# Reordering of the per-batch attention schedule on TensorE, ScalarE and VectorE, with the layer-norm root steps moved to the end of the batch

A Trainium2 kernel in raw Bass, reviewed for correctness before it was run.

## The reference

~~~python
import numpy as np
import jax
import jax.numpy as jnp
def _softmax(x, axis=-1):
    return jax.nn.softmax(x, axis=axis)
def _gelu(x):
    return jax.nn.gelu(x, approximate=True)
def _silu(x):
    return jax.nn.silu(x)
def _sigmoid(x):
    return jax.nn.sigmoid(x)
def _layernorm(x, axis=-1, eps=1e-05):
    m = jnp.mean(x, axis=axis, keepdims=True)
    v = jnp.var(x, axis=axis, keepdims=True)
    return (x - m) / jnp.sqrt(v + eps)
def _scatter_add(tgt, idx, src, axis=0):
    return tgt.at[idx].add(src)
def _segment_sum(src, seg, n):
    return jax.ops.segment_sum(src, seg, n)
kernel_name = 'mk_adj_ffn_d1_adj_r2_1f863c'
def setup_inputs(seed: int=0):
    np.random.seed(seed)
    _w = jnp.asarray
    def _rec_inputs():
        import jax
        import jax.numpy as jnp
        _gk = jax.random.key(seed)
        x = -0.0002928 + 1 * jax.random.normal(jax.random.fold_in(_gk, 1), (32, 256, 256), jnp.float32)
        _a = jax.random.bernoulli(jax.random.fold_in(_gk, 2), 0.0625, (256, 256))
        adj = _a.astype(jnp.int32)
        return (x, adj)
    x, adj = _rec_inputs()
    def _L0_gnn_setup():
        import jax, jax.numpy as jnp
        import numpy as np
        D_MODEL = 256
        NUM_HEADS = 8
        D_HEAD = D_MODEL // NUM_HEADS
        B, N = (4, 1024)
        key = jax.random.key(seed)
        ks = jax.random.split(key, 10)
        s = 1.0 / np.sqrt(D_MODEL)
        inp = {'h': jax.random.normal(ks[0], (B, N, D_MODEL), dtype=jnp.float32), 'adj': jax.random.randint(ks[1], (N, N), 0, 2, dtype=jnp.int32), 'Wq': jax.random.uniform(ks[2], (D_MODEL, D_MODEL), jnp.float32, -s, s), 'bq': jax.random.uniform(ks[3], (D_MODEL,), jnp.float32, -s, s), 'Wk': jax.random.uniform(ks[4], (D_MODEL, D_MODEL), jnp.float32, -s, s), 'bk': jax.random.uniform(ks[5], (D_MODEL,), jnp.float32, -s, s), 'Wv': jax.random.uniform(ks[6], (D_MODEL, D_MODEL), jnp.float32, -s, s), 'bv': jax.random.uniform(ks[7], (D_MODEL,), jnp.float32, -s, s), 'Wo': jax.random.uniform(ks[8], (D_MODEL, D_MODEL), jnp.float32, -s, s), 'bo': jax.random.uniform(ks[9], (D_MODEL,), jnp.float32, -s, s)}
        return inp
    _L0_gnn_all = _L0_gnn_setup()
    _L0_gnn_in = {k: v for k, v in _L0_gnn_all.items() if k in ('Wq', 'bq', 'Wk', 'bk', 'Wv', 'bv', 'Wo', 'bo')}
    del _L0_gnn_all
    def _L0_ffn_setup():
        import jax, jax.numpy as jnp
        import numpy as np
        NEXPERTS = 16
        key = jax.random.key(seed)
        k1, k2, k3, k4 = jax.random.split(key, 4)
        B, S, D = (4, 1024, 256)
        E, Sets, F = (16, 4, 32)
        scale = 0.02
        return {'x': jax.random.normal(k1, (B, S, D), dtype=jnp.float32), 'controller': jax.random.normal(k2, (D, E, Sets), dtype=jnp.float32) * scale, 'f1': jax.random.normal(k3, (D, E, Sets, F), dtype=jnp.float32) * scale, 'f2': jax.random.normal(k4, (E, Sets, F, D), dtype=jnp.float32) * scale}
    _L0_ffn_all = _L0_ffn_setup()
    _L0_ffn_in = {k: v for k, v in _L0_ffn_all.items() if k in ('controller', 'f1', 'f2')}
    del _L0_ffn_all
    return {'x': x, 'adj': adj, 'L0_gnn_Wq': _L0_gnn_in['Wq'], 'L0_gnn_bq': _L0_gnn_in['bq'], 'L0_gnn_Wk': _L0_gnn_in['Wk'], 'L0_gnn_bk': _L0_gnn_in['bk'], 'L0_gnn_Wv': _L0_gnn_in['Wv'], 'L0_gnn_bv': _L0_gnn_in['bv'], 'L0_gnn_Wo': _L0_gnn_in['Wo'], 'L0_gnn_bo': _L0_gnn_in['bo'], 'L0_ffn_controller': _L0_ffn_in['controller'], 'L0_ffn_f1': _L0_ffn_in['f1'], 'L0_ffn_f2': _L0_ffn_in['f2']}
def reference(x, adj, L0_gnn_Wq, L0_gnn_bq, L0_gnn_Wk, L0_gnn_bk, L0_gnn_Wv, L0_gnn_bv, L0_gnn_Wo, L0_gnn_bo, L0_ffn_controller, L0_ffn_f1, L0_ffn_f2):
    import jax
    import jax.numpy as jnp
    def _L0_gnn_ref(h, adj, Wq, bq, Wk, bk, Wv, bv, Wo, bo):
        import jax, jax.numpy as jnp
        import numpy as np
        D_MODEL = 256
        NUM_HEADS = 8
        D_HEAD = D_MODEL // NUM_HEADS
        B, N = (4, 1024)
        b, n, _ = h.shape
        def split_heads(x):
            return x.reshape(b, n, NUM_HEADS, D_HEAD).transpose(0, 2, 1, 3)
        q = split_heads(h @ Wq.T + bq)
        k = split_heads(h @ Wk.T + bk)
        v = split_heads(h @ Wv.T + bv)
        scale = 1.0 / np.sqrt(D_HEAD)
        scores = jnp.einsum('bhqd,bhkd->bhqk', q, k) * scale
        mask = (adj == 0)[None, None, :, :]
        scores = jnp.where(mask, -jnp.inf, scores)
        attn = jax.nn.softmax(scores, axis=-1)
        out = jnp.einsum('bhqk,bhkd->bhqd', attn, v)
        out = out.transpose(0, 2, 1, 3).reshape(b, n, D_MODEL)
        return out @ Wo.T + bo
    def _L0_ffn_ref(x, controller, f1, f2):
        import jax, jax.numpy as jnp
        import numpy as np
        NEXPERTS = 16
        B, S, D = x.shape
        t = NEXPERTS
        grouped = x.reshape(B, S // t, t, D)
        cont_logits = jnp.einsum('bgtd,des->bgtes', grouped, controller)
        tie = jnp.linspace(0.0, 1e-06, t, dtype=x.dtype).reshape(t, 1, 1)
        cont_logits = cont_logits + tie
        cont_perm = (cont_logits == jnp.max(cont_logits, axis=-3, keepdims=True)).astype(x.dtype)
        intermediate = jnp.einsum('bgtd,desf->bgtesf', grouped, f1)
        inner = jnp.einsum('bgtesf,bgtes->bgesf', intermediate, cont_perm)
        inner = jax.nn.relu(inner)
        inter2 = jnp.einsum('bgesf,esfd->bgesd', inner, f2)
        result = jnp.einsum('bgesd,bgtes->bgtd', inter2, cont_perm)
        return result.reshape(B, S, D)
    x = x + _L0_gnn_ref(_layernorm(x, axis=-1), adj, L0_gnn_Wq, L0_gnn_bq, L0_gnn_Wk, L0_gnn_bk, L0_gnn_Wv, L0_gnn_bv, L0_gnn_Wo, L0_gnn_bo)
    x = x + _L0_ffn_ref(_layernorm(x, axis=-1), L0_ffn_controller, L0_ffn_f1, L0_ffn_f2)
    return x
_drawn_inputs = setup_inputs
def setup_inputs(seed=0):
    import zlib
    import numpy as np
    out = dict(_drawn_inputs(seed))
    spreads = {}
    factors = {'L0_gnn_bq': 28.886, 'L0_gnn_bk': 64.0, 'L0_gnn_bv': 2.804}
    for name, (base, spread) in spreads.items():
        noise = np.random.default_rng([zlib.crc32(name.encode()), seed]).standard_normal(out[name].shape)
        drawn = base * np.exp(spread * noise) if base else spread * noise
        out[name] = jnp.asarray(drawn.astype(out[name].dtype))
    for name, factor in factors.items():
        out[name] = (out[name] * factor).astype(out[name].dtype)
    return out
~~~

## The kernel before

This version passed the check below.

Parts that the change does not touch are left out, as marked.

~~~python
from contextlib import ExitStack
import numpy as np
import concourse.bass as bass
from concourse import mybir
F32 = mybir.dt.float32
F32R = mybir.dt.float32r
BF16 = mybir.dt.bfloat16
I32 = mybir.dt.int32
ALU = mybir.AluOpType
ACT = mybir.ActivationFunctionType
AX = mybir.AxisListType
P = 128
HEADS = 8
EPS = 1e-5
MASKED = 3.0e38
HIGHEST = 3.4e38
T = 16
def gnn_moe_kernel(nc, x, adj, Wq, bq, Wk, bk, Wv, bv, Wo, bo, controller, f1, f2, out):
    B, N, D = x.shape
    DH = D // HEADS
    KT = D // P
    QT = N // P
    G = HEADS * DH // P
    HPG = P // DH
    PAIRS = HEADS // 2
    SCALE = float(1.0 / np.sqrt(DH))
    TILES = B * N // P
    ES = controller.shape[1] * controller.shape[2]
    F = f1.shape[3]
    CT = 16
    CHUNKS = TILES // CT
    UT = 4
    UNITS = CT // UT
    GPT = P // T
    CG = CT * GPT
    CP = CG // 2
    QUADS = ES // 4
    SLOTS = 5
    NORMS = 4
    REGIONS = 7
    AHEAD = 2
    INNERS = 8
    PAIRS_OF_BANKS = 3
    assert D == 2 * P and N == 2 * P and DH == 32 and ES == 64 and F == 32 and CG == P and B % 4 == 0
    scratch = nc.dram_tensor("scratch", (CHUNKS * CG, ES * D), F32, kind="Internal").ap()
    def by_group(c, q):
        rows = slice(c * CG, c * CG + CG) if isinstance(c, int) else bass.ds(c * CG, CG)
        return scratch[rows, 4 * q * D:4 * (q + 1) * D]
    def by_expert(c, tile):
        first = c * CG + GPT * tile
        rows = slice(first, first + GPT) if isinstance(c, int) else bass.ds(first, GPT)
        return scratch[rows, :].rearrange("(c two) (e d) -> (two e) c d", two=2, d=D)
    xt = x.rearrange("b (t p) d -> p (b t) d", p=P)
    ot = out.rearrange("b (t p) d -> p (b t) d", p=P)
    with ExitStack() as ctx:
        def sb(name, shape, dt=F32):
            return ctx.enter_context(nc.sbuf_tensor(name, shape, dt))
        def sem(name):
            return ctx.enter_context(nc.semaphore(name))
# ... lines 60 to 77 left out
        nmax = sb("nmax", [P, 2, QT, 2])
        sums = sb("sums", [P, HEADS, QT])
        rsum = sb("rsum", [P, HEADS, QT])
        nanv = sb("nanv", [P, 2, QT])
        floor = (nc.sbuf_base + 31) // 32 * 32
# ... lines 83 to 91 left out
        WT = place("WT", [P, 4, KT, D])
# ... lines 93 to 97 left out
        OT = place("OT", [P, G, N])
# ... lines 99 to 106 left out
        XS = place("XS", [P, KT, ES, CG])
        stage = place("stage", [P, SLOTS, 4, D])
        h2, permT = [None] * NORMS, [None] * REGIONS
        h2[3] = place("h2_3", [P, UT, D])
        for r in (6, 2, 5, 4, 3):
# ... lines 112 to 120 left out
        LT = place("LT", [P, UT * P // 2])
        XRlast = nc.alloc_sbuf_tensor_at("XRlast", [P, CT, 4, D], F32, offset=floor)
        XR = stage
        assert max(at[0], attention_end) <= nc.sbuf_usable_end
        banks = ctx.enter_context(nc.psum_tensor("bank", [P, 8, 512], F32))
        bank = [banks[:, i, :] for i in range(8)]
        S = bank[0:3]
        PTb = bank[4:6]
        Ob = bank[6]
        M = (bank[7], bank[3])
# ... lines 131 to 182 left out
        def in_loop(n):
            return not isinstance(n, int)
        def batches(eng, body):
            body(0, 0, False)
# ... lines 187 to 194 left out
        def xtile(i):
            return X1[:, i, :] if isinstance(i, int) else X1[:, bass.ds(i, 1), :].rearrange("p o d -> p (o d)")
        def prev(b):
            return b - 1
        def s_bank(n):
            return S[n % 3]
        def copy_selected(copy, tile, hf):
            first = GPT * tile + 4 * hf
            return copy(XS[:, :, :, first:first + 4].rearrange("p k e (j two) -> p k e j two", two=2),
                        banks[:, 4 + 2 * hf:6 + 2 * hf, 0:2 * P].rearrange("p j (k two e) -> p k e j two", k=KT, two=2))
        def out_bank(s):
# ... lines 206 to 228 left out
        def _(sp):
# ... lines 230 to 233 left out
            def stack_parts(b, par):
                sp.wait_ge(q_saved, b + 1)
                sp.wait_ge(k_saved, b + 1)
                for j in range(HPG):
                    for r in range(4):
                        if not (isinstance(b, int) and b == 0 and j < 2 and r > 1):
                            sp.dma_start(*stack_rows(par, j, r)).then_inc(stacked[par][j // 2], 16)
            for b in range(6):
# ... lines 242 to 295 left out
        def _(pool):
# ... lines 297 to 322 left out
            def batch(b, par, last):
                add_bo(b, par, last)
                if isinstance(b, int) and b == B - 2:
                    pool.wait_ge(early_root, 1)
                    norm_unit(0)
# ... lines 328 to 346 left out
        def _(pe):
# ... lines 348 to 361 left out
            def bias_product():
# ... lines 363 to 365 left out
                last.then_inc(bias_ready, 1)
            def h_transpose(b):
                pe.wait_ge(ln_done, b + 1)
                if in_loop(b) or b > 0:
# ... lines 370 to 375 left out
            def project(w, m, ready):
# ... lines 377 to 380 left out
                last.then_inc(ready, 1)
            def q_project(b):
                pe.wait_ge(hT_saved, b + 1)
                if isinstance(b, int) and b < 3:
                    if in_loop(b) or b > 0:
                        pe.wait_ge(q_saved, b)
# ... lines 387 to 393 left out
            def v_project(b):
# ... lines 395 to 399 left out
                last.then_inc(v_ready, 1)
            def scores(b, par, n):
                pr, t = divmod(n, 2)
                if pr < 2 and t == 0:
                    pe.wait_ge(stacked[par][pr], 128 * (b // 2 + 1) if isinstance(b, int) else (b - par) * 64 + 128)
                before = n - 3 if n > 2 else (-2, -1, -3)[n]
# ... lines 406 to 412 left out
                last.then_inc(s_ready, 1)
            def p_transpose(b, h):
                pr = h // 2
                if h % 2 == 0:
# ... lines 417 to 438 left out
            def r_transpose(b, last):
                pe.wait_ge(rexp_done, b + 1)
                if not last:
                    pe.wait_ge(q_saved, b + 3)
                else:
# ... lines 444 to 450 left out
            def o_project(b):
                pe.wait_ge(onorm_done, b + 1)
                pe.wait_ge(rbc_saved, b + 1)
                for t in range(QT):
                    for g in range(G):
                        last = nc.tensor.matmul(M[1][:, t * D:t * D + D], OT[:, g, t * P:t * P + P], WT[:, 3, g, :],
                                                start=(g == 0), stop=(g == G - 1))
                last.then_inc(wo_ready, 1)
            def unit_transpose(n, ks=(bank[0], bank[1])):
                pe.wait_ge(h2_done, n + 1)
                for k in range(KT):
                    for t in range(UT):
                        last = nc.tensor.transpose(ks[k][:, t * P:t * P + P],
                                                   h2[n % NORMS][:, t, k * P:k * P + P], ident[:, :])
                last.then_inc(h2T_ready, 1)
            def logits(n, into=bank[2]):
                pe.wait_ge(h2T_saved, n + 1)
                if n > 0:
                    pe.wait_ge(perm_saved, n)
                for k in range(KT):
                    for half in range(2):
                        r = slice(64 * half, 64 * half + 64)
                        own = h2T[:, k, :].rearrange("p (c two t) -> p c two t", two=2, t=T)[:, :, half, :]
                        last = nc.tensor.matmul(into[r, 0:UT * P // 2], ctl[:, k, :], own,
                                                start=(k == 0), stop=(k == KT - 1))
                last.then_inc(log_ready, 1)
            def one_hot_transpose(n, into=bank[2]):
                pe.wait_ge(perm_done, n + 1)
                for t in range(UT):
                    last = nc.tensor.transpose(into[:, t * P:t * P + P],
                                               permT[region(n)][:, t * P:t * P + P], ident[:, :])
                last.then_inc(pbt_ready, 1)
            h_transpose(0)
            pe.wait_ge(wt_saved, 4)
            q_project(0)
            k_project(0)
            v_project(0)
            bias_product()
            h_transpose(1)
            pe.wait_ge(bias_done, 1)
            def batch(b, par, last):
                first = isinstance(b, int) and b == 0
                late = isinstance(b, int) and b >= B - 2
                scores(b, par, 0)
                if not first:
                    p_transpose(prev(b), 6)
                    p_transpose(prev(b), 7)
                if last:
                    unit_transpose(0, (M[0], M[1]))
                if not last:
                    k_project(b + 1)
                scores(b, par, 1)
                if not last:
                    q_project(b + 1)
                scores(b, par, 2)
                if last:
                    pe.wait_ge(ctl_in, 16)
                    logits(0, M[0])
                scores(b, par, 3)
                if not last:
                    v_project(b + 1)
                scores(b, par, 4)
                p_transpose(b, 0)
                if not first:
                    r_transpose(prev(b), last)
                p_transpose(b, 1)
                if not first:
                    pv(prev(b), 1 - par, 1)
                if last:
                    one_hot_transpose(0, M[0])
                p_transpose(b, 2)
                scores(b, par, 5)
                p_transpose(b, 3)
                scores(b, par, 6)
                scores(b, par, 7)
                if not first:
                    o_project(prev(b))
                p_transpose(b, 4)
                p_transpose(b, 5)
                if last:
                    pe.wait_ge(perm_saved, 1)
                    pe.wait_ge(res_done, b)
                    unit_transpose(1, (M[0], M[1]))
                pv(b, par, 0)
                if not late:
                    h_transpose(b + 2)
            batches(pe, batch)
            p_transpose(B - 1, 6)
            p_transpose(B - 1, 7)
            logits(1, M[0])
            pv(B - 1, 1, 1)
            r_transpose(B - 1, True)
            o_project(B - 1)
            pe.wait_ge(onorm_done, B)
            pe.wait_ge(perm_done, AHEAD)
            def select(n, t):
                tile = n * UT + t
                if t == 0:
                    pe.wait_ge(perm_saved, n + 1)
                if tile > 0:
                    pe.wait_ge(sel_dve, tile)
                    pe.wait_ge(sel_act, tile)
                if t == 0 and n > 0 and n % UNITS == 0:
                    pe.wait_ge(st_dve, n // UNITS * QUADS)
                    pe.wait_ge(st_act, n // UNITS * QUADS)
                for k in range(KT):
                    for j in range(4):
                        r = slice(32 * j, 32 * j + 32)
                        last = nc.tensor.matmul(bank[4 + j][:, k * P:k * P + P], h2[n % NORMS][r, t, k * P:k * P + P],
                                                permR[r, n % 2, t * P:t * P + P], start=True, stop=True)
                last.then_inc(sel_ready, 1)
            def expand(c, q):
                if q > 1:
                    per, before = relu_half(q - 2)
                    pe.wait_ge((in_act, in_dve)[q % 2], c * per + before + 1)
                for k in range(KT):
                    for j in range(4):
                        last = nc.tensor.matmul(bank[q % 2][32 * j:32 * j + 32, 0:CG],
                                                f1s[:, k, 4 * q + j, :], XS[:, k, 4 * q + j, :],
                                                start=(k == 0), stop=(k == KT - 1))
                last.then_inc(in_ready, 1)
            def contract(c, q):
                n = c * QUADS + q
                per, before = relu_half(q)
                pe.wait_ge((in_act, in_dve)[q % 2], c * per + before + 1)
                if q == 1:
                    if c > 0:
                        pe.wait_ge(fin_done, c * (CT // 2))
                    following = min((c + 1) * UNITS, CHUNKS * UNITS - 1)
                    pe.wait_ge(perm_saved, following + 1)
# ... lines 581 to 652 left out
        def _(act):
# ... lines 654 to 660 left out
            def save_weight(w):
                act.wait_ge(wt_ready, w + 1)
                nc.scalar.mul(WT[:, w, :, :], bank[w][:, :], -SCALE if w == 0 else 1.0).then_inc(wt_saved, 1)
            def save_h2T(n, ks=(bank[0], bank[1])):
                act.wait_ge(h2T_ready, n + 1)
                for k in range(KT):
                    last = nc.scalar.copy(h2T[:, k, :], ks[k][:, :])
                last.then_inc(h2T_saved, 1)
            def save_one_hot(n, src=bank[2]):
                act.wait_ge(pbt_ready, n + 1)
                nc.scalar.copy(permR[:, n % 2, :], src[:, :]).then_inc(perm_saved, 1)
            def save_hT(b):
                act.wait_ge(hT_ready, b + 1)
                nc.scalar.copy(hT[:, :, :], M[0][:, :]).then_inc(hT_saved, 1)
# ... lines 675 to 688 left out
            def save_high(b, par, which, ready, bias, done):
                act.wait_ge(ready, b + 1)
                if which == 1 or isinstance(b, int) and b == 0:
                    for h in range(2):
                        if in_loop(b) or b > 1:
# ... lines 694 to 698 left out
            def save_q(b, par):
                save_high(b, par, 0, q_ready, bqs, q_high)
            def save_k(b, par):
                save_high(b, par, 1, k_ready, bks, k_high)
            def exps(b, n):
                pr, t = divmod(n, 2)
                if n == 0:
                    if in_loop(b) or b > 0:
                        act.wait_ge(rexp_done, b)
                act.wait_ge(max_done, b * 8 + n + 1)
                for h in range(2):
                    last = nc.scalar.activation(Ps[:, pr % 2, t, h, :], Ps[:, pr % 2, t, h, :],
                                                ACT.Exp, bias=nmax[:, pr % 2, t, h:h + 1], scale=-1.0,
                                                accum_out=sums[:, 2 * pr + h, t:t + 1])
                last.then_inc(exp_done, 1)
            def save_pt(b, h):
                act.wait_ge(pt_ready, b * 8 + h + 1)
                if in_loop(b) or 2 * b + h // 4 - 1 > 0:
                    act.wait_ge(pv_ready, 2 * b + h // 4 - 1)
                nc.scalar.copy(PTs[:, h, :], PTb[h % 2][:, :]).then_inc(pt_act, 1)
            def save_rbc(b):
                act.wait_ge(rbc_ready, b + 1)
                nc.scalar.copy(rbc[:, :, :], M[1][:, :]).then_inc(rbc_saved, 1)
            save_weight(0)
            save_weight(1)
            apply_norm(0, 0)
            save_weight(2)
            act.wait_ge(b_in, 16 * 3)
            nc.scalar.mul(bqs[:, :], bqs[:, :], -SCALE).then_inc(act_chain, 1)
            save_weight(3)
            act.wait_ge(act_chain, 1)
            save_hT(0)
            save_q(0, 0)
            save_k(0, 0)
            act.wait_ge(q_saved, 1)
            act.wait_ge(k_saved, 1)
            for j in range(2):
                for r in (2, 3):
                    act.dma_start(*stack_rows(0, j, r)).then_inc(stacked[0][0], 16)
            save_v(0, 0)
            apply_norm(1, 1)
            save_hT(1)
            def batch(b, par, last):
                first = isinstance(b, int) and b == 0
                late = isinstance(b, int) and b >= B - 2
                if not late:
                    apply_norm(b + 2, par)
                exps(b, 0)
                if not last:
                    save_k(b + 1, 1 - par)
                if not first:
                    save_pt(prev(b), 7)
                if last:
                    save_h2T(0, (M[0], M[1]))
                if not last:
                    save_q(b + 1, 1 - par)
                exps(b, 1)
                exps(b, 2)
                exps(b, 3)
                if not first:
                    save_rbc(prev(b))
                save_pt(b, 1)
                exps(b, 4)
                if not last:
                    save_v(b + 1, 1 - par)
                exps(b, 5)
                save_pt(b, 3)
                if last:
                    save_one_hot(0, M[0])
                exps(b, 6)
                exps(b, 7)
                save_pt(b, 5)
                if last:
                    save_h2T(1, (M[0], M[1]))
                if not late:
                    save_hT(b + 2)
            batches(act, batch)
            save_pt(B - 1, 7)
            save_rbc(B - 1)
            def save_selected(c, u, t):
                act.wait_ge(sel_ready, c * CT + u * UT + t + 1)
                copy_selected(nc.scalar.copy, u * UT + t, 1).then_inc(sel_act, 1)
            def unit(c, u):
                n = c * UNITS + u
                ahead = n + AHEAD < CHUNKS * UNITS
                if ahead:
                    save_h2T(n + AHEAD)
                save_selected(c, u, 0)
                if n + 1 < CHUNKS * UNITS:
                    save_one_hot(n + 1)
                save_selected(c, u, 1)
                save_selected(c, u, 2)
                save_selected(c, u, 3)
            def experts(c):
                def save_inner(q):
                    act.wait_ge(in_ready, c * QUADS + q + 1)
                    if q >= INNERS:
                        act.wait_ge(f2_ready, (c * QUADS + q - INNERS) * 2 + 2)
                    nc.scalar.activation(inner[:, q % INNERS, :], bank[q % 2][:, 0:CG], ACT.Relu).then_inc(in_act, 1)
                save_inner(0)
                for q in range(QUADS):
                    if q + 1 < QUADS and (q + 1) % 2 == 0:
                        save_inner(q + 1)
                    act.wait_ge(f2_ready, (c * QUADS + q) * 2 + 2)
                    s = q % SLOTS
                    if landed(c, q) > 16:
                        act.wait_ge(moved[s], landed(c, q) - 16)
                    nc.scalar.copy(*products(q, 1)).then_inc(st_act, 1)
            for c in range(CHUNKS):
                for u in range(UNITS):
                    unit(c, u)
                experts(c)
        @block.vector
        def _(dve):
            chain = [0, 0]
            def link(ins):
                chain[1] += 1
                ins.then_inc(dve_chain, 1)
                dve.wait_ge(dve_chain, chain[0] + chain[1])
            def mark(ins):
                chain[1] += 1
                ins.then_inc(dve_chain, 1)
            def chain_wait():
                dve.wait_ge(dve_chain, chain[0] + chain[1])
            def root_step(i, variance, buffer):
                X, Y, A, C = (buffer[:, j, :] for j in range(4))
                if i == 0:
                    return nc.vector.tensor_scalar(X, variance, EPS, None, ALU.add)
                if i == 1:
                    return nc.vector.tensor_scalar(Y.bitcast(I32), X.bitcast(I32), -0.5, float(0x5f3759df),
# ... lines 829 to 834 left out
            ROOT_STEPS = 11
            def roots_step(i, tiles, done):
                chain_wait()
                ins = root_step(i, mv2[:, tiles, 1], roots[:, :, tiles])
                if i == ROOT_STEPS - 1:
                    ins.then_inc(done, 1)
                else:
                    mark(ins)
            def sums_of(b):
                for half in range(2):
                    dve.wait_ge(x_in[half], (b // 2) * 16 + 16 if isinstance(b, int) else b * 8 + 16)
                mark(nc.vector.memset(newt[:, :], 0.0))
                for t in range(2 * QT):
                    last = nc.vector.bn_stats(stats[:, t, :], xtile(b * QT + t))
                mark(last)
            def mean_variance(dst, tiles):
                chain_wait()
                nc.vector.memset(newt[:, :], 0.0)
                for t in range(tiles):
                    last = nc.vector.bn_aggr(dst[:, t, :], stats[:, t, :])
                mark(last)
            def step(i, b):
                chain_wait()
                if i == 1:
                    if in_loop(b) or b > 0:
                        dve.wait_ge(ln_done, b)
                if i < ROOT_STEPS:
                    mark(root_step(i, mv[:, :, 1], root))
                else:
                    nc.vector.scalar_tensor_tensor(shift[:, :], mv[:, :, 0], -1.0, root[:, 1, :], ALU.mult, ALU.mult)\
                        .then_inc(root_done, 2)
            def save_low(b, par, which, g):
                if g == 0:
                    dve.wait_ge((q_high, k_high)[which], b + 1)
                low = nc.vector.scalar_tensor_tensor(parts[:, par, 2 * which + 1, g, :], M[1 - which][:, g * N:g * N + N],
                                                     (bqs, bks)[which][:, g:g + 1],
                                                     parts[:, par, 2 * which, g, :].bitcast(F32), ALU.add, ALU.subtract)
                if g == G - 1:
                    low.then_inc((q_saved, k_saved)[which], 1)
            def maximum(b, n, between=None):
                pr, t = divmod(n, 2)
                if t == 0:
                    if in_loop(b) or b * 8 + (2 * pr - 2) > 0:
                        dve.wait_ge(pt_ready, b * 8 + (2 * pr - 2))
                dve.wait_ge(s_ready, b * 8 + n + 1)
                nc.vector.memset(gate[:, n:n + 1], 0.0)
                for h in range(2):
                    last = nc.vector.tensor_tensor_reduce(
                        out=Ps[:, pr % 2, t, h, :], in0=s_bank(n)[:, h * N:h * N + N], in1=masks[:, t, :],
                        scale=1.0, scalar=HIGHEST, op0=ALU.add, op1=ALU.min, accum_out=nmax[:, pr % 2, t, h:h + 1])
                    if h == 0 and between is not None:
                        between()
                last.then_inc(max_done, 1)
            def save_pt(b, h):
                dve.wait_ge(pt_ready, b * 8 + h + 1)
                if in_loop(b) or 2 * b + h // 4 - 1 > 0:
                    dve.wait_ge(pv_ready, 2 * b + h // 4 - 1)
                nc.vector.tensor_copy(PTs[:, h, :], PTb[h % 2][:, :]).then_inc(pt_dve, 1)
            def reciprocals(b):
                dve.wait_ge(exp_done, b * 8 + 8)
                link(nc.vector.reciprocal(rsum[:, :, :], sums[:, :, :]))
                for t in range(QT):
                    last = nc.vector.tensor_scalar(
                        rexp[:, t, :].rearrange("p (h d) -> p h d", h=HEADS),
                        rsum[:, :, t:t + 1].broadcast_to([P, HEADS, DH]), nanv[:, 1, t:t + 1], None, ALU.mult)
                last.then_inc(rexp_done, 1)
            def normalise(b):
                dve.wait_ge(rbc_saved, b + 1)
                dve.wait_ge(pv_ready, 2 * b + 2)
                nc.vector.tensor_tensor(OT[:, :, :], Ob[:, :].rearrange("p (g q) -> p g q", g=G), rbc[:, :, :],
                                        ALU.mult)\
                    .then_inc(onorm_done, 1)
            def residual(b):
                dve.wait_ge(wo_ready, b + 1)
                dve.wait_ge(bo_added, b + 1)
                xb = xbatch(X1, b)
                nc.vector.tensor_tensor(xb, xb, M[1][:, :].rearrange("p (t d) -> p t d", t=QT), ALU.add)\
                    .then_inc(res_done, 1)
            def sums_of_result(b):
                dve.wait_ge(res_done, b + 1)
                nc.vector.memset(newt[:, :], 0.0)
                for t in range(QT):
                    last = nc.vector.bn_stats(stats[:, t, :], xtile(b * QT + t))
                mark(last)
            def keep_statistics(b):
                chain_wait()
                tiles = slice(b * QT, b * QT + QT) if isinstance(b, int) else bass.ds(b * QT, QT)
                nc.vector.tensor_copy(mv2[:, tiles, :], mvr[:, :, :])
            def tied_logits(n, src=bank[2]):
                dve.wait_ge(log_ready, n + 1)
                mark(nc.vector.tensor_tensor(LT[:, :].rearrange("p (g t) -> p g t", t=T),
                                             src[:, 0:UT * P // 2].rearrange("p (g t) -> p g t", t=T),
                                             tie[:, :, :].broadcast_to([P, UT * GPT // 2, T]), ALU.add))
            def group_maximum():
                chain_wait()
                mark(nc.vector.tensor_reduce(gmax[:, :], LT[:, :].rearrange("p (g t) -> p g t", t=T), AX.X, ALU.max))
            def one_hot(n):
                chain_wait()
                if n < REGIONS:
                    dve.wait_ge(zeroed, T + (2, 2, 3, 4, 5, 6, 7)[n])
                if n >= REGIONS:
                    dve.wait_ge(sc_ready, (n - REGIONS + 1) * (CT // 2) // UNITS)
                for half in range(2):
                    r = slice(64 * half, 64 * half + 64)
                    own = permT[region(n)][r, :].rearrange("p (c two t) -> p c two t", two=2, t=T)[:, :, half, :]
                    last = nc.vector.tensor_tensor(own, LT[r, :].rearrange("p (g t) -> p g t", t=T),
                                                   gmax[r, :].unsqueeze(2).broadcast_to([64, UT * 4, T]), ALU.is_equal)
                last.then_inc(perm_done, 1)
            sums_of(0)
            mean_variance(mv, 2 * QT)
            for i in range(ROOT_STEPS + 1):
                step(i, 0)
            dve.wait_ge(adj_in, 16)
            link(nc.vector.tensor_scalar(adjf, adjs, 0, None, ALU.not_equal))
            link(nc.vector.tensor_reduce(nanv[:, 0, :], adjf, AX.X, ALU.max))
            link(nc.vector.reciprocal(nanv[:, 1, :], nanv[:, 0, :]))
            link(nc.vector.tensor_tensor(nanv[:, 1, :], nanv[:, 1, :], nanv[:, 0, :], ALU.mult))
            link(nc.vector.tensor_scalar(masks[:, :, :], adjf, 0.0, MASKED, ALU.is_equal, ALU.mult))
            dve.wait_ge(b_in, 16 * 3)
            nc.vector.tensor_copy(bvx, bvs[:, :].unsqueeze(2).broadcast_to([P, KT, P])).then_inc(setup_dve, 1)
            for which in range(2):
                for g in range(G):
                    save_low(0, 0, which, g)
            dve.wait_ge(bias_ready, 1)
            dve.wait_ge(bo_in, 16)
            nc.vector.tensor_tensor(bob[:, :, :], bob[:, :, :],
                                    bank[4][:, 0:D].unsqueeze(1).broadcast_to([P, 2, D]), ALU.add).then_inc(bias_done, 1)
            sums_of(2)
            mean_variance(mv, 2 * QT)
            for i in range(ROOT_STEPS + 1):
                step(i, 2)
            before = chain[1]
            FRONT = 3 + ROOT_STEPS
            BACK = 3
            PAIR = FRONT + 2 * BACK
            assert PAIR % 2 == 0
            def batch(b, par, last):
                first = isinstance(b, int) and b == 0
                ahead = par == 1 and (in_loop(b) or b + 4 < B)
                def norm_step(i):
                    if ahead:
                        step(i, b + 3)
                    elif isinstance(b, int) and b == B - 3 and i < ROOT_STEPS:
                        roots_step(i, slice(0, (B - 4) * QT), early_root)
                if isinstance(b, int) and b > B - 4:
                    chain[0], chain[1] = chain[0] + chain[1], 0
                else:
                    chain[0], chain[1] = (before if first else
                                          (b - par) * (PAIR // 2) + (before - BACK + 1 + par * BACK)), 0
                maximum(b, 0)
                if ahead:
                    sums_of(b + 3)
                    mean_variance(mv, 2 * QT)
                maximum(b, 1, lambda: norm_step(0))
                if not last:
                    save_low(b + 1, 1 - par, 1, 0)
                    norm_step(1)
                    save_low(b + 1, 1 - par, 1, 1)
                if not first:
                    save_pt(prev(b), 6)
                norm_step(2)
                maximum(b, 2, lambda: norm_step(3))
                if last:
                    tied_logits(0, M[0])
                norm_step(4)
                if not last:
                    save_low(b + 1, 1 - par, 0, 0)
                    norm_step(5)
                    save_low(b + 1, 1 - par, 0, 1)
                norm_step(6)
                maximum(b, 3, lambda: norm_step(7))
                norm_step(8)
                if last:
                    group_maximum()
                save_pt(b, 0)
                if last:
                    one_hot(0)
                norm_step(9)
                maximum(b, 4, lambda: norm_step(10))
                norm_step(11)
                if not first:
                    normalise(prev(b))
                maximum(b, 5)
                maximum(b, 6)
                save_pt(b, 2)
                maximum(b, 7)
                if not first:
                    residual(prev(b))
                save_pt(b, 4)
                if not first:
                    sums_of_result(prev(b))
                    mean_variance(mvr, QT)
                    keep_statistics(prev(b))
                reciprocals(b)
            batches(dve, batch)
            chain[0], chain[1] = chain[0] + chain[1], 0
            save_pt(B - 1, 6)
            tied_logits(1, M[0])
            group_maximum()
            normalise(B - 1)
            one_hot(1)
            residual(B - 1)
            sums_of_result(B - 1)
            mean_variance(mvr, QT)
            keep_statistics(B - 1)
            mark(nc.vector.memset(rsum[:, :, :], 0.0))
            def save_selected(c, u, t):
                dve.wait_ge(sel_ready, c * CT + u * UT + t + 1)
                copy_selected(nc.vector.tensor_copy, u * UT + t, 0).then_inc(sel_dve, 1)
            def late_root_steps(c, u, t):
                if c == 0 and u * UT + t < ROOT_STEPS:
                    roots_step(u * UT + t, slice((B - 4) * QT, TILES), late_root)
            def finish(c, s):
                n = c * (CT // 2) + s
                dve.wait_ge(sc_ready, n + 1)
                xb = X1[:, 2 * n:2 * n + 2, :]
                product = out_bank(s) if c == CHUNKS - 1 else bank[3]
                nc.vector.tensor_tensor(xb, xb, product[:, :].rearrange("p (t d) -> p t d", t=2), ALU.add)\
                    .then_inc(fin_done, 1)
            def unit(c, u):
                n = c * UNITS + u
                ahead = n + AHEAD < CHUNKS * UNITS
                pairs = scatters(u) if c > 0 else ()
                save_selected(c, u, 0)
                late_root_steps(c, u, 0)
                if pairs:
                    finish(c - 1, pairs[0])
                save_selected(c, u, 1)
                late_root_steps(c, u, 1)
                if ahead:
                    tied_logits(n + AHEAD)
                save_selected(c, u, 2)
                late_root_steps(c, u, 2)
                if pairs:
                    finish(c - 1, pairs[1])
                if ahead:
                    group_maximum()
                save_selected(c, u, 3)
# ... lines 1073 to 1077 left out
            def experts(c):
                def save_inner(q):
                    dve.wait_ge(in_ready, c * QUADS + q + 1)
                    if q >= INNERS:
                        dve.wait_ge(f2_ready, (c * QUADS + q - INNERS) * 2 + 2)
                    nc.vector.tensor_scalar(inner[:, q % INNERS, :], bank[q % 2][:, 0:CG], 0.0, None, ALU.max)\
                        .then_inc(in_dve, 1)
                for q in range(QUADS):
                    if q + 1 < QUADS and (q + 1) % 2 == 1:
                        save_inner(q + 1)
                    dve.wait_ge(f2_ready, (c * QUADS + q) * 2 + 1)
# ... lines 1089 to 1099 left out
_INS = ['x', 'adj', 'L0_gnn_Wq', 'L0_gnn_bq', 'L0_gnn_Wk', 'L0_gnn_bk', 'L0_gnn_Wv', 'L0_gnn_bv', 'L0_gnn_Wo',
        'L0_gnn_bo', 'L0_ffn_controller', 'L0_ffn_f1', 'L0_ffn_f2']
def kernel(**inputs):
# ... lines 1103 to 1106 left out
    for name in _INS:
        a = np.ascontiguousarray(inputs[name])
        arrays[f"in_{name}"] = a
        args.append(nc.dram_tensor(f"in_{name}", a.shape, mybir.dt.from_np(a.dtype), kind="ExternalInput").ap())
    shape = inputs['x'].shape
    args.append(nc.dram_tensor("out_0", shape, F32, kind="ExternalOutput").ap())
# ... lines 1113 to 1116 left out
~~~

## The change

The change re-times one attention batch so that the K and Q projections of the next batch follow the first score product at once. Transposes of the softmax weights move behind later scores, so TensorE should wait less on the exponentials. On VectorE the twelve root steps for upcoming layer norms move from the front of the batch into gaps around the last maxima, the residual and the reciprocals. ScalarE's saves are reordered to match, and semaphore targets stay as they were.

~~~diff
--- before.py
+++ after.py
@@ -491,50 +491,49 @@
             def batch(b, par, last):
                 first = isinstance(b, int) and b == 0
                 late = isinstance(b, int) and b >= B - 2
                 scores(b, par, 0)
-                if not first:
-                    p_transpose(prev(b), 6)
-                    p_transpose(prev(b), 7)
                 if last:
                     unit_transpose(0, (M[0], M[1]))
                 if not last:
                     k_project(b + 1)
+                    q_project(b + 1)
                 scores(b, par, 1)
-                if not last:
-                    q_project(b + 1)
+                if not first:
+                    p_transpose(prev(b), 6)
+                    p_transpose(prev(b), 7)
                 scores(b, par, 2)
+                scores(b, par, 3)
                 if last:
                     pe.wait_ge(ctl_in, 16)
                     logits(0, M[0])
-                scores(b, par, 3)
                 if not last:
                     v_project(b + 1)
                 scores(b, par, 4)
-                p_transpose(b, 0)
+                scores(b, par, 5)
                 if not first:
                     r_transpose(prev(b), last)
+                p_transpose(b, 0)
                 p_transpose(b, 1)
                 if not first:
                     pv(prev(b), 1 - par, 1)
+                p_transpose(b, 2)
+                p_transpose(b, 3)
                 if last:
                     one_hot_transpose(0, M[0])
-                p_transpose(b, 2)
-                scores(b, par, 5)
-                p_transpose(b, 3)
                 scores(b, par, 6)
                 scores(b, par, 7)
                 if not first:
                     o_project(prev(b))
                 p_transpose(b, 4)
-                p_transpose(b, 5)
+                if not late:
+                    h_transpose(b + 2)
                 if last:
                     pe.wait_ge(perm_saved, 1)
                     pe.wait_ge(res_done, b)
                     unit_transpose(1, (M[0], M[1]))
                 pv(b, par, 0)
-                if not late:
-                    h_transpose(b + 2)
+                p_transpose(b, 5)
             batches(pe, batch)
             p_transpose(B - 1, 6)
             p_transpose(B - 1, 7)
             logits(1, M[0])
@@ -742,22 +741,21 @@
                 first = isinstance(b, int) and b == 0
                 late = isinstance(b, int) and b >= B - 2
                 if not late:
                     apply_norm(b + 2, par)
-                exps(b, 0)
-                if not last:
-                    save_k(b + 1, 1 - par)
-                if not first:
-                    save_pt(prev(b), 7)
                 if last:
                     save_h2T(0, (M[0], M[1]))
                 if not last:
+                    save_k(b + 1, 1 - par)
                     save_q(b + 1, 1 - par)
+                exps(b, 0)
+                if not first:
+                    save_pt(prev(b), 7)
                 exps(b, 1)
                 exps(b, 2)
-                exps(b, 3)
                 if not first:
                     save_rbc(prev(b))
+                exps(b, 3)
                 save_pt(b, 1)
                 exps(b, 4)
                 if not last:
                     save_v(b + 1, 1 - par)
@@ -765,14 +763,14 @@
                 save_pt(b, 3)
                 if last:
                     save_one_hot(0, M[0])
                 exps(b, 6)
+                if not late:
+                    save_hT(b + 2)
+                if last:
+                    save_h2T(1, (M[0], M[1]))
                 exps(b, 7)
                 save_pt(b, 5)
-                if last:
-                    save_h2T(1, (M[0], M[1]))
-                if not late:
-                    save_hT(b + 2)
             batches(act, batch)
             save_pt(B - 1, 7)
             save_rbc(B - 1)
             def save_selected(c, u, t):
@@ -889,11 +887,13 @@
                 dve.wait_ge(pt_ready, b * 8 + h + 1)
                 if in_loop(b) or 2 * b + h // 4 - 1 > 0:
                     dve.wait_ge(pv_ready, 2 * b + h // 4 - 1)
                 nc.vector.tensor_copy(PTs[:, h, :], PTb[h % 2][:, :]).then_inc(pt_dve, 1)
-            def reciprocals(b):
+            def reciprocals(b, between):
                 dve.wait_ge(exp_done, b * 8 + 8)
-                link(nc.vector.reciprocal(rsum[:, :, :], sums[:, :, :]))
+                mark(nc.vector.reciprocal(rsum[:, :, :], sums[:, :, :]))
+                between()
+                chain_wait()
                 for t in range(QT):
                     last = nc.vector.tensor_scalar(
                         rexp[:, t, :].rearrange("p (h d) -> p h d", h=HEADS),
                         rsum[:, :, t:t + 1].broadcast_to([P, HEADS, DH]), nanv[:, 1, t:t + 1], None, ALU.mult)
@@ -909,13 +909,15 @@
                 dve.wait_ge(bo_added, b + 1)
                 xb = xbatch(X1, b)
                 nc.vector.tensor_tensor(xb, xb, M[1][:, :].rearrange("p (t d) -> p t d", t=QT), ALU.add)\
                     .then_inc(res_done, 1)
-            def sums_of_result(b):
+            def sums_of_result(b, between=None):
                 dve.wait_ge(res_done, b + 1)
                 nc.vector.memset(newt[:, :], 0.0)
                 for t in range(QT):
                     last = nc.vector.bn_stats(stats[:, t, :], xtile(b * QT + t))
+                    if t == 0 and between is not None:
+                        between()
                 mark(last)
             def keep_statistics(b):
                 chain_wait()
                 tiles = slice(b * QT, b * QT + QT) if isinstance(b, int) else bass.ds(b * QT, QT)
@@ -980,53 +982,53 @@
                     chain[0], chain[1] = chain[0] + chain[1], 0
                 else:
                     chain[0], chain[1] = (before if first else
                                           (b - par) * (PAIR // 2) + (before - BACK + 1 + par * BACK)), 0
-                maximum(b, 0)
                 if ahead:
                     sums_of(b + 3)
                     mean_variance(mv, 2 * QT)
-                maximum(b, 1, lambda: norm_step(0))
+                maximum(b, 0)
                 if not last:
                     save_low(b + 1, 1 - par, 1, 0)
-                    norm_step(1)
                     save_low(b + 1, 1 - par, 1, 1)
+                maximum(b, 1)
+                maximum(b, 2)
+                if not last:
+                    save_low(b + 1, 1 - par, 0, 0)
+                    save_low(b + 1, 1 - par, 0, 1)
                 if not first:
                     save_pt(prev(b), 6)
-                norm_step(2)
-                maximum(b, 2, lambda: norm_step(3))
+                maximum(b, 3)
                 if last:
                     tied_logits(0, M[0])
-                norm_step(4)
-                if not last:
-                    save_low(b + 1, 1 - par, 0, 0)
-                    norm_step(5)
-                    save_low(b + 1, 1 - par, 0, 1)
-                norm_step(6)
-                maximum(b, 3, lambda: norm_step(7))
-                norm_step(8)
+                save_pt(b, 0)
                 if last:
                     group_maximum()
-                save_pt(b, 0)
+                maximum(b, 4)
                 if last:
                     one_hot(0)
-                norm_step(9)
-                maximum(b, 4, lambda: norm_step(10))
-                norm_step(11)
                 if not first:
                     normalise(prev(b))
                 maximum(b, 5)
-                maximum(b, 6)
+                norm_step(0)
+                maximum(b, 6, lambda: norm_step(1))
+                norm_step(2)
                 save_pt(b, 2)
-                maximum(b, 7)
+                norm_step(3)
+                maximum(b, 7, lambda: norm_step(4))
+                norm_step(5)
                 if not first:
                     residual(prev(b))
+                norm_step(6)
                 save_pt(b, 4)
+                norm_step(7)
                 if not first:
-                    sums_of_result(prev(b))
+                    sums_of_result(prev(b), lambda: norm_step(8))
                     mean_variance(mvr, QT)
+                    norm_step(9)
                     keep_statistics(prev(b))
-                reciprocals(b)
+                norm_step(10)
+                reciprocals(b, lambda: norm_step(11))
             batches(dve, batch)
             chain[0], chain[1] = chain[0] + chain[1], 0
             save_pt(B - 1, 6)
             tied_logits(1, M[0])
~~~

## The check

The check is the build for the chip, then a run in the instruction-level simulator with its race detector on. The run must end, and the outputs must be finite and agree with the reference within bounds. The ways it can end:

A. it passes
B. a data race: two accesses to the same memory (SBUF, PSUM or DRAM) that nothing orders, a PSUM bank conflict among them
C. a semaphore race: a wait that different increments can meet, or an increment or clear that is not ordered with a wait and can change what the wait sees
D. deadlock or hang: instructions wait on each other for ever, whether the build finds the cycle, the simulator stops, or the run times out
E. NaN or inf turns up in an output or on the way
F. wrong values: finite, but they differ from the reference by more than the check allows
G. a read of memory that was never written or still holds another tile's data, or an access out of bounds
H. the build refuses the kernel: no space, an operand or instruction that the hardware rules do not allow, or a check of the builder such as low-precision accumulation
I. the chip stops the program with an error

## The review, before the run

**VectorE chain counts.** An `ahead` batch still makes 2 marks in `sums_of`, 1 in `mean_variance` and 11 root marks, which is FRONT = 14. The back still makes 3: `sums_of_result`, `mean_variance(mvr)`, and the reciprocal, now a `mark`. PAIR = 20 holds. Steps 8 and 9 are skipped only when `first`, and batch 0 is not `ahead`. Safe.

**Root and statistics buffers.** `mv`, `mvr` and `root` are separate. `stats` is rewritten by `sums_of` only after the reciprocals' `chain_wait`. `step(1)` waits for `ln_done >= b+3`, which ScalarE meets with its first call of the batch. Step 11 waits for nothing that depends on the next `apply_norm`. Safe.

**Softmax buffers.** The transposes keep the order 6, 7, 0 to 5, so the `pt_ready` counts hold. `maximum(b, 2)` needs `pt_ready >= 8b`; heads 6 and 7 now precede `scores(b, par, 2)`, and head 7 needs only ScalarE's save of head 5. `maximum(b, 4)` needs head 1, whose bank ScalarE frees after `exps(b, 0)`. No cycle found.

**Early ScalarE saves.** `save_rbc(b-1)` before `exps(b, 3)` needs `r_transpose`, which needs `q_saved >= b+2`, written after `maximum(b, 2)`. `save_hT(b+2)` before `exps(b, 7)` needs `h_transpose`, which follows head 4 and so `exps(b, 5)`. Both close. Pool's part for `unit_transpose(1)` is not shown, so a small doubt about a hang remains.

**Bank 7, `M[0]`.** In the last batch `unit_transpose(0, (M[0], M[1]))` overwrites the bank that held V of batch 31. `save_v(31)` precedes `exps(30, 5)` on ScalarE, and TensorE waits for that before head 4 of batch 30. Safe.

**Bank 3, `M[1]`: the least trusted place.** Take B = 32.

- In batch 30 TensorE runs `o_project(29)` into `M[1]`. VectorE's `residual(29)` reads that bank after `maximum(30, 7)`.
- In batch 31 TensorE runs `scores(31, 1, 0)`, then `unit_transpose(0, (M[0], M[1]))`, whose k = 1 transposes write all of `M[1]`.
- `unit_transpose` waits only on `pe.wait_ge(h2_done, n + 1)`. From the visible code, unit 0 comes from Pool in batch B-2 after `early_root`, which VectorE raises in batch 29, before `residual(29)` runs.
- `scores(31, 1, 0)` uses `before = -2`, so it appears to need `max_done >= 247`, that is `maximum(30, 6)`. Its `stacked` wait goes back to `q_saved` and `k_saved` early in batch 30. Neither reaches the residual.
- The other late TensorE work of batch 30 needs `save_pt(30, 2)`, ScalarE saves and `normalise(29)`. All of it can finish before `maximum(30, 7)` and the residual.

In the old order `p_transpose(30, 6)` stood before this transpose. It reuses `PTb[0]`, so it needs VectorE's `save_pt(30, 4)`, which follows `residual(29)` in program order. That incidental wait protected `M[1]`. Moving heads 6 and 7 behind `scores(b, par, 1)` removes it, and nothing replaces it.

Compare unit 1, which has `pe.wait_ge(res_done, b)`, and `q_project`, which seems to have its own `res_done` wait in ordinary batches. Unit 0 would need `res_done >= B - 2`, that is 30.

So a TensorE write and a VectorE read of bank 3 are unordered. The Trainium skill's PSUM page says to guard by bank and quadrant, because the hardware does not arbitrate. Timing may often let the residual win, so values could survive, but a happens-before detector should report it.

**Numerics, shapes and space** are unchanged, as no operand or allocation differs.

Chances: A 0.14, B 0.72, C 0.02, D 0.06, E 0.01, F 0.03, G 0.01, H 0.01, I 0.00.

Forecast: B.

## The result

The version failed with a data race.

~~~text
PsumBankConflict: PSUM bank conflict (core 0): PE WRITE(bank) and the earlier DVE READ(bank) both use PSUM bank 3, partitions 0-31, and nothing orders them: the earlier instruction is DVE instruction #2213 and engine PE is only synchronized with DVE instructions through #2207. Two engines may not access one 2048-byte PSUM bank within the same 32-partition quadrant at the same time, reads included and whether or not their bytes overlap (here partitions 0-127 on DVE and 0-127 on PE): the bank is one single-ported RAM per partition and the hardware does not arbitrate. On trn2 the NEFF runs to completion and NRT reports TRAINIUM_NC_ERROR_TYPE_PSUM_COLLISION (NRT_EXEC_COMPLETED_WITH_ERR, code 1004), a colliding read can return corrupted data and a colliding Activation or DVE write is mostly dropped; measured for every pairing of a PE write, an Activation read or write and a DVE read or write in one block, clean across quadrants and across banks. Order the two with a semaphore wait, or put them on different banks. (neuron-cc's scheduler fences such pairs, in a pass concourse does not run; Tile serializes the accesses to each PSUM bank.)
Prior Instruction I-6261 : DVE TensorTensor wait:S[bo_added]>=30 out=[dt.float32@X1_set+14848:[[16384, 128], [1, 512]]] in=[dt.float32@X1_set+14848:[[16384, 128], [1, 512]], dt.float32@bank_set+1536:[[4096, 128], [1, 512]]] op=AluOpType.add  update:S[res_done]++1
Current Instruction I-1818 :  PE Matmult out=[dt.float32@bank_set+1536:[[4096, 128], [1, 128]]] in=[dt.float32@ident_set:[[128, 128], [1, 128]], dt.float32@h2_0_70_set+128:[[1024, 128], [1, 128]]] start_tensor_calc=True stop_tensor_calc=True is_transpose=True tile_size=(128, 128) tile_position=(0, 0) 
~~~

## The repair

A later version passed the same check. Against the failing version:

~~~diff
--- before.py
+++ after.py
@@ -487,18 +487,19 @@
             v_project(0)
             bias_product()
             h_transpose(1)
             pe.wait_ge(bias_done, 1)
             def batch(b, par, last):
                 first = isinstance(b, int) and b == 0
                 late = isinstance(b, int) and b >= B - 2
                 scores(b, par, 0)
                 if last:
+                    pe.wait_ge(res_done, b - 1)
                     unit_transpose(0, (M[0], M[1]))
                 if not last:
                     k_project(b + 1)
                     q_project(b + 1)
                 scores(b, par, 1)
                 if not first:
                     p_transpose(prev(b), 6)
                     p_transpose(prev(b), 7)
                 scores(b, par, 2)
~~~

## Why

**What collided.** The DVE instruction in the message waits for `S[bo_added]>=30` and writes `X1_set+14848`. One batch holds 2 tiles of 256 floats, and 14848 / 512 = 29, so this is `residual(29)`. It reads `bank_set+1536`; 1536 / 512 = 3, which is bank 3, or `M[1]`. The row length 16384 = 32 × 512 gives B = 32.

The PE instruction has `is_transpose=True`, reads `h2_0_70_set+128` and writes 128 columns at the start of bank 3. That is the k = 1, t = 0 transpose of `unit_transpose(0, (M[0], M[1]))` in the last batch, b = 31.

**Why nothing orders them.** `residual(prev(b))` runs on VectorE in batch 30, after `maximum(30, 7)` and before `save_pt(30, 4)`. TensorE writes its source with `o_project(29)`, also in batch 30. In batch 31 TensorE runs `scores(31, 1, 0)` and then the transpose.

`unit_transpose` itself waits only on `pe.wait_ge(h2_done, n + 1)`. Unit 0 is normalised by Pool in batch 30 after `pool.wait_ge(early_root, 1)`. VectorE raises `early_root` in batch 29, so this path does not reach `residual(29)`.

The scores wait appears to reach only `maximum(30, 6)`, since `before` is -2 and 31 * 8 - 2 + 1 = 247. The lines of that wait are left out. As far as the printed lines show, the rest of TensorE's batch 30 depends on VectorE work no later than `save_pt(30, 2)`.

The message agrees: PE is "only synchronized with DVE instructions through #2207", while the residual is #2213. Which source line #2207 is, is not worked out here.

**What the change removed.** Before it, `p_transpose(prev(b), 6)` stood ahead of the unit transpose. Head 6 takes `PTb[0]`, which holds head 4 until `save_pt(30, 4)` copies it out, and that copy follows `residual(29)` in VectorE's order. The wait for the transpose buffer therefore also covered bank 3. The body of `p_transpose` is left out, but the earlier version passed and this account fits it. The change put heads 6 and 7 after `scores(b, par, 1)`, behind the bank write.

**The repair.** It adds `pe.wait_ge(res_done, b - 1)` before `unit_transpose(0, (M[0], M[1]))`. With b = 31 the target is 30. `residual` increments `res_done` once per batch from 0, so the thirtieth increment belongs to `residual(29)`, and the semaphore rides on the very instruction that reads the bank. This is a real cure: TensorE cannot make this write to bank 3 before that read has completed.

It adds no cycle. The residual needs `o_project(29)` and `scores(30, 0, 7)`, both earlier in TensorE's order. Its Pool input, `bo_added`, is partly left out, but the repaired version passed.

**What has no part in it.** The repair keeps the new order of heads 6 and 7, the early ScalarE saves, the moved root steps, and the `mark` and `between` form of `reciprocals`. None of them had to be undone. The repaired version passed the same check, so the check found no further fault behind the first.

**Not settled.** The tool calls the read the earlier instruction, so in this run the simulator took the read first. Whether the outputs would have agreed with the reference without the detector is not run.

## On a chip

It can do harm on a chip: the Trainium skill's page on PSUM says that a TensorE write beside a VectorE access of one bank and quadrant is not arbitrated, ends with status 1004 and can return wrong data to the reader, and the tool message says the same. If the transpose ran first, the code also shows that the residual of batch 29 would add transposed `h2` values instead of the output projection. Whether the two overlap in time on a chip is not run.

## The review in hindsight

The forecast was right, and it named both instructions, the bank and the batch. The deciding step was to ask what `unit_transpose` really waits for, `pe.wait_ge(h2_done, n + 1)`, and to trace that semaphore to `early_root` in batch 29, ahead of `residual(29)`.

The second step was to find what had ordered the pair before: `p_transpose(30, 6)` needs `PTb[0]`, hence `save_pt(30, 4)`, hence everything VectorE does ahead of it.

Its comparison with unit 1, which has `pe.wait_ge(res_done, b)`, led to the target `B - 2`, that is 30. The repair's `b - 1` has the same value at b = 31.

No real flaw stands out. The reach of the scores wait rested on lines that are left out, and the review said "appears".

## What to carry to other kernels

When instructions on one engine are moved, list for each moved instruction not only the buffer its own wait guards but every later instruction that relied on that wait in passing. Then check each write to a shared PSUM bank in the new order against the last access to that bank by each other engine, trip by trip, and most of all in the first and last trips, where other code may take the bank. Where the order holds only through a wait for a different buffer, wait at the write on the semaphore that the earlier access itself raises.
